# Order of the layer-norm statistics pieces in the opening schedule of the first batch

A Trainium2 kernel in raw Bass, reviewed for correctness before it was run.

## The reference

~~~python
import numpy as np
import jax
import jax.numpy as jnp
def _softmax(x, axis=-1):
    return jax.nn.softmax(x, axis=axis)
def _gelu(x):
    return jax.nn.gelu(x, approximate=True)
def _silu(x):
    return jax.nn.silu(x)
def _sigmoid(x):
    return jax.nn.sigmoid(x)
def _layernorm(x, axis=-1, eps=1e-05):
    m = jnp.mean(x, axis=axis, keepdims=True)
    v = jnp.var(x, axis=axis, keepdims=True)
    return (x - m) / jnp.sqrt(v + eps)
def _scatter_add(tgt, idx, src, axis=0):
    return tgt.at[idx].add(src)
def _segment_sum(src, seg, n):
    return jax.ops.segment_sum(src, seg, n)
kernel_name = 'mk_flamingo_gated_d2_seqx_r8_10b4d6'
def setup_inputs(seed: int=0):
    np.random.seed(seed)
    _w = jnp.asarray
    def _rec_inputs():
        import jax
        import jax.numpy as jnp
        _rk = jax.random.key(seed)
        x = 7.22e-05 + 1 * jax.random.normal(jax.random.fold_in(_rk, 1), (4, 256, 256), jnp.float32)
        _lenS = 256 - jax.random.randint(jax.random.fold_in(_rk, 7), (4,), 0, max(1, 256 // 4) + 1, jnp.int32)
        _lenS2 = 1601 - jax.random.randint(jax.random.fold_in(_rk, 8), (4,), 0, max(1, 1601 // 4) + 1, jnp.int32)
        _ctx_1024P = jax.random.normal(jax.random.fold_in(_rk, 11), (4, 16, 128), jnp.float32)
        _ctx_1024c = jax.random.dirichlet(jax.random.fold_in(_rk, 511), 0.3 * jnp.ones((16,), jnp.float32), (4, 1601))
        _ctx_1024t = jnp.einsum('bsk,bkd->bsd', _ctx_1024c, _ctx_1024P)
        _ctx_1024t = _ctx_1024t * jax.lax.rsqrt(jnp.mean(jnp.square(_ctx_1024t)) + 1e-12) * 0.953939
        ctx_1024 = -0.000673644 + 1.00013 * (_ctx_1024t + 0.3 * jax.random.normal(jax.random.fold_in(_rk, 611), (4, 1601, 128), jnp.float32))
        _validS = jnp.arange(256)[None, :] < _lenS[:, None]
        _validS2 = jnp.arange(1601)[None, :] < _lenS2[:, None]
        _causal = jnp.tril(jnp.ones((256, 256), dtype=bool))
        mask_BxS2_bf1 = jnp.ones((4, 1601), dtype=bool)
        _g = jax.random.normal(jax.random.fold_in(_rk, 9001), (2, 2), jnp.float32)
        _g = jnp.sign(_g) * jnp.maximum(jnp.abs(_g), 1.0) + (_g == 0) * 1.0
        g_xattn = _g[0]
        g_ffn = _g[1]
        return (x, ctx_1024, mask_BxS2_bf1, g_xattn, g_ffn)
    x, ctx_1024, mask_BxS2_bf1, g_xattn, g_ffn = _rec_inputs()
    def _L0_xattn_setup():
        import jax, jax.numpy as jnp
        import numpy as np
        B, S1, S2, DCA = (2, 256, 128, 16)
        QDIM, KDIM, H = (256, 128, 16)
        HD = QDIM // H
        SCALE = HD ** (-0.5)
        EPS = 1e-06
        DCA_WEIGHT = 1.0
        def _ln(t, w, b):
            m = jnp.mean(t, axis=-1, keepdims=True)
            v = jnp.var(t, axis=-1, keepdims=True)
            return (t - m) * jax.lax.rsqrt(v + EPS) * w + b
        def _attn(q, k, v):
            s = jnp.einsum('bhqd,bhkd->bhqk', q, k) * SCALE
            p = jax.nn.softmax(s, axis=-1)
            return jnp.einsum('bhqk,bhkd->bhqd', p, v)
        key = jax.random.key(seed)
        ks = jax.random.split(key, 8)
        w = lambda k, shape: jax.random.normal(k, shape, jnp.float32) * 0.02
        return {'x': jax.random.normal(ks[0], (B, S1, QDIM), jnp.float32), 'y': jax.random.normal(ks[1], (B, S2 + DCA, KDIM), jnp.float32), 'Wq': w(ks[2], (QDIM, QDIM)), 'bq': jnp.zeros((QDIM,), jnp.float32), 'Wk': w(ks[3], (KDIM, QDIM)), 'bk': jnp.zeros((QDIM,), jnp.float32), 'Wv': w(ks[4], (KDIM, QDIM)), 'bv': jnp.zeros((QDIM,), jnp.float32), 'Wkv_dca': w(ks[5], (KDIM, 2 * QDIM)), 'bkv_dca': jnp.zeros((2 * QDIM,), jnp.float32), 'qn_w': jnp.ones((HD,), jnp.float32), 'qn_b': jnp.zeros((HD,), jnp.float32), 'kn_w': jnp.ones((HD,), jnp.float32), 'kn_b': jnp.zeros((HD,), jnp.float32), 'kn_dca_w': jnp.ones((HD,), jnp.float32), 'kn_dca_b': jnp.zeros((HD,), jnp.float32), 'Wo': w(ks[6], (QDIM, QDIM)), 'bo': jnp.zeros((QDIM,), jnp.float32)}
    _L0_xattn_all = _L0_xattn_setup()
    _L0_xattn_in = {k: v for k, v in _L0_xattn_all.items() if k in ('Wq', 'bq', 'Wk', 'bk', 'Wv', 'bv', 'Wkv_dca', 'bkv_dca', 'qn_w', 'qn_b', 'kn_w', 'kn_b', 'kn_dca_w', 'kn_dca_b', 'Wo', 'bo')}
    del _L0_xattn_all
    def _L0_ffn_setup():
        import jax, jax.numpy as jnp
        import numpy as np
        B, S, EMB = (4, 256, 256)
        LAT, HID = (64, 128)
        E, K = (16, 8)
        SCALE = 2.5
        def _w(key, shape, fan_in):
            return jax.random.normal(key, shape, jnp.float32) * fan_in ** (-0.5)
        def _sqrelu(x):
            return jnp.square(jax.nn.relu(x))
        key = jax.random.key(seed)
        ks = jax.random.split(key, 11)
        return {'x': jax.random.normal(ks[0], (B, S, EMB), jnp.float32), 'sw1': _w(ks[1], (HID, EMB), EMB), 'swg': _w(ks[2], (HID, EMB), EMB), 'sw2': _w(ks[3], (EMB, HID), HID), 'rw1': _w(ks[4], (E, HID, LAT), LAT), 'rwg': _w(ks[5], (E, HID, LAT), LAT), 'rw2': _w(ks[6], (E, LAT, HID), HID), 'Wg': _w(ks[7], (E, EMB), EMB), 'Wdown': _w(ks[8], (LAT, EMB), EMB), 'Wup': _w(ks[9], (EMB, LAT), LAT), 'biases': jnp.zeros((E,), jnp.float32)}
    _L0_ffn_all = _L0_ffn_setup()
    _L0_ffn_in = {k: v for k, v in _L0_ffn_all.items() if k in ('sw1', 'swg', 'sw2', 'rw1', 'rwg', 'rw2', 'Wg', 'Wdown', 'Wup', 'biases')}
    del _L0_ffn_all
    def _L1_xattn_setup():
        import jax, jax.numpy as jnp
        import numpy as np
        N_HEADS = 16
        N_KV_HEADS = 8
        HEAD_DIM = 128
        D_TEXT = 256
        D_VISION = 128
        GROUPS = N_HEADS // N_KV_HEADS
        key = jax.random.key(seed)
        ks = jax.random.split(key, 6)
        B, T_text, T_vis = (4, 256, 72)
        text_hidden = jax.random.normal(ks[0], (B, T_text, D_TEXT), dtype=jnp.float32)
        vision_tokens = jax.random.normal(ks[1], (B, T_vis, D_VISION), dtype=jnp.float32)
        vision_mask = jnp.ones((B, T_vis), dtype=bool)
        s = 0.02
        Wq = jax.random.normal(ks[2], (D_TEXT, N_HEADS * HEAD_DIM), dtype=jnp.float32) * s
        Wk = jax.random.normal(ks[3], (D_VISION, N_KV_HEADS * HEAD_DIM), dtype=jnp.float32) * s
        Wv = jax.random.normal(ks[4], (D_VISION, N_KV_HEADS * HEAD_DIM), dtype=jnp.float32) * s
        Wo = jax.random.normal(ks[5], (N_HEADS * HEAD_DIM, D_TEXT), dtype=jnp.float32) * s
        return {'text_hidden': text_hidden, 'vision_tokens': vision_tokens, 'vision_mask': vision_mask, 'Wq': Wq, 'Wk': Wk, 'Wv': Wv, 'Wo': Wo}
    _L1_xattn_all = _L1_xattn_setup()
    _L1_xattn_in = {k: v for k, v in _L1_xattn_all.items() if k in ('Wq', 'Wk', 'Wv', 'Wo')}
    del _L1_xattn_all
    def _L1_ffn_setup():
        import jax, jax.numpy as jnp
        import numpy as np
        D_MODEL = 256
        D_EXPERT = 1024
        EPS = 1e-08
        def ternary_quant(w):
            scale = jnp.mean(jnp.abs(w)) + EPS
            q = jnp.clip(jnp.round(w / scale), -1.0, 1.0) * scale
            return w + jax.lax.stop_gradient(q - w)
        key = jax.random.key(seed)
        k_x, k_up, k_gate, k_down = jax.random.split(key, 4)
        std_in = 1.0 / np.sqrt(D_MODEL)
        std_exp = 1.0 / np.sqrt(D_EXPERT)
        return {'x': jax.random.normal(k_x, (4, 256, D_MODEL), dtype=jnp.float32), 'W_up': jax.random.normal(k_up, (D_EXPERT, D_MODEL), dtype=jnp.float32) * std_in, 'W_gate': jax.random.normal(k_gate, (D_EXPERT, D_MODEL), dtype=jnp.float32) * std_in, 'W_down': jax.random.normal(k_down, (D_MODEL, D_EXPERT), dtype=jnp.float32) * std_exp}
    _L1_ffn_all = _L1_ffn_setup()
    _L1_ffn_in = {k: v for k, v in _L1_ffn_all.items() if k in ('W_up', 'W_gate', 'W_down')}
    del _L1_ffn_all
    return {'x': x, 'ctx_1024': ctx_1024, 'mask_BxS2_bf1': mask_BxS2_bf1, 'g_xattn': g_xattn, 'g_ffn': g_ffn, 'L0_xattn_Wq': _L0_xattn_in['Wq'], 'L0_xattn_bq': _L0_xattn_in['bq'], 'L0_xattn_Wk': _L0_xattn_in['Wk'], 'L0_xattn_bk': _L0_xattn_in['bk'], 'L0_xattn_Wv': _L0_xattn_in['Wv'], 'L0_xattn_bv': _L0_xattn_in['bv'], 'L0_xattn_Wkv_dca': _L0_xattn_in['Wkv_dca'], 'L0_xattn_bkv_dca': _L0_xattn_in['bkv_dca'], 'L0_xattn_qn_w': _L0_xattn_in['qn_w'], 'L0_xattn_qn_b': _L0_xattn_in['qn_b'], 'L0_xattn_kn_w': _L0_xattn_in['kn_w'], 'L0_xattn_kn_b': _L0_xattn_in['kn_b'], 'L0_xattn_kn_dca_w': _L0_xattn_in['kn_dca_w'], 'L0_xattn_kn_dca_b': _L0_xattn_in['kn_dca_b'], 'L0_xattn_Wo': _L0_xattn_in['Wo'], 'L0_xattn_bo': _L0_xattn_in['bo'], 'L0_ffn_sw1': _L0_ffn_in['sw1'], 'L0_ffn_swg': _L0_ffn_in['swg'], 'L0_ffn_sw2': _L0_ffn_in['sw2'], 'L0_ffn_rw1': _L0_ffn_in['rw1'], 'L0_ffn_rwg': _L0_ffn_in['rwg'], 'L0_ffn_rw2': _L0_ffn_in['rw2'], 'L0_ffn_Wg': _L0_ffn_in['Wg'], 'L0_ffn_Wdown': _L0_ffn_in['Wdown'], 'L0_ffn_Wup': _L0_ffn_in['Wup'], 'L0_ffn_biases': _L0_ffn_in['biases'], 'L1_xattn_Wq': _L1_xattn_in['Wq'], 'L1_xattn_Wk': _L1_xattn_in['Wk'], 'L1_xattn_Wv': _L1_xattn_in['Wv'], 'L1_xattn_Wo': _L1_xattn_in['Wo'], 'L1_ffn_W_up': _L1_ffn_in['W_up'], 'L1_ffn_W_gate': _L1_ffn_in['W_gate'], 'L1_ffn_W_down': _L1_ffn_in['W_down']}
def reference(x, ctx_1024, mask_BxS2_bf1, g_xattn, g_ffn, L0_xattn_Wq, L0_xattn_bq, L0_xattn_Wk, L0_xattn_bk, L0_xattn_Wv, L0_xattn_bv, L0_xattn_Wkv_dca, L0_xattn_bkv_dca, L0_xattn_qn_w, L0_xattn_qn_b, L0_xattn_kn_w, L0_xattn_kn_b, L0_xattn_kn_dca_w, L0_xattn_kn_dca_b, L0_xattn_Wo, L0_xattn_bo, L0_ffn_sw1, L0_ffn_swg, L0_ffn_sw2, L0_ffn_rw1, L0_ffn_rwg, L0_ffn_rw2, L0_ffn_Wg, L0_ffn_Wdown, L0_ffn_Wup, L0_ffn_biases, L1_xattn_Wq, L1_xattn_Wk, L1_xattn_Wv, L1_xattn_Wo, L1_ffn_W_up, L1_ffn_W_gate, L1_ffn_W_down):
    import jax
    import jax.numpy as jnp
    def _L0_xattn_ref(x, y, Wq, bq, Wk, bk, Wv, bv, Wkv_dca, bkv_dca, qn_w, qn_b, kn_w, kn_b, kn_dca_w, kn_dca_b, Wo, bo):
        import jax, jax.numpy as jnp
        import numpy as np
        B, S1, S2, DCA = (2, 256, 128, 16)
        QDIM, KDIM, H = (256, 128, 16)
        HD = QDIM // H
        SCALE = HD ** (-0.5)
        EPS = 1e-06
        DCA_WEIGHT = 1.0
        def _ln(t, w, b):
            m = jnp.mean(t, axis=-1, keepdims=True)
            v = jnp.var(t, axis=-1, keepdims=True)
            return (t - m) * jax.lax.rsqrt(v + EPS) * w + b
        def _attn(q, k, v):
            s = jnp.einsum('bhqd,bhkd->bhqk', q, k) * SCALE
            p = jax.nn.softmax(s, axis=-1)
            return jnp.einsum('bhqk,bhkd->bhqd', p, v)
        b, s1, _ = x.shape
        y_dca = y[:, -DCA:, :]
        y_main = y[:, :-DCA, :]
        kv_dca = (y_dca @ Wkv_dca + bkv_dca).reshape(b, DCA, 2, H, HD)
        k_dca = _ln(kv_dca[:, :, 0], kn_dca_w, kn_dca_b)
        v_dca = kv_dca[:, :, 1]
        s2 = y_main.shape[1]
        q = _ln((x @ Wq + bq).reshape(b, s1, H, HD), qn_w, qn_b)
        kv = jnp.concatenate([y_main @ Wk + bk, y_main @ Wv + bv], axis=-1)
        kv = kv.reshape(b, s2, H, 2 * HD)
        k = _ln(kv[..., :HD], kn_w, kn_b)
        v = kv[..., HD:]
        qT = q.transpose(0, 2, 1, 3)
        ctx = _attn(qT, k.transpose(0, 2, 1, 3), v.transpose(0, 2, 1, 3))
        ctx = ctx.transpose(0, 2, 1, 3).reshape(b, s1, QDIM)
        ctx_dca = _attn(qT, k_dca.transpose(0, 2, 1, 3), v_dca.transpose(0, 2, 1, 3))
        ctx_dca = ctx_dca.transpose(0, 2, 1, 3).reshape(b, s1, QDIM)
        ctx = ctx + DCA_WEIGHT * ctx_dca
        return ctx @ Wo + bo
    def _L0_ffn_ref(x, sw1, swg, sw2, rw1, rwg, rw2, Wg, Wdown, Wup, biases):
        import jax, jax.numpy as jnp
        import numpy as np
        B, S, EMB = (4, 256, 256)
        LAT, HID = (64, 128)
        E, K = (16, 8)
        SCALE = 2.5
        def _w(key, shape, fan_in):
            return jax.random.normal(key, shape, jnp.float32) * fan_in ** (-0.5)
        def _sqrelu(x):
            return jnp.square(jax.nn.relu(x))
        b, s, d = x.shape
        x2 = x.reshape(-1, d)
        shared = x2 @ sw1.T * _sqrelu(x2 @ swg.T) @ sw2.T
        xl = x2 @ Wdown.T
        probas = jax.nn.sigmoid(x2 @ Wg.T)
        _, idx = jax.lax.top_k(probas + biases, K)
        p = jnp.take_along_axis(probas, idx, axis=-1)
        p = p / p.sum(-1, keepdims=True) * SCALE
        T = x2.shape[0]
        w_dense = jnp.zeros((T, E), x2.dtype).at[jnp.arange(T)[:, None], idx].add(p)
        acc = jnp.zeros_like(xl)
        for e in range(E):
            ye = xl @ rw1[e].T * _sqrelu(xl @ rwg[e].T) @ rw2[e].T
            acc = acc + w_dense[:, e:e + 1] * ye
        out = shared + acc @ Wup.T
        return out.reshape(b, s, d)
    def _L1_xattn_ref(text_hidden, vision_tokens, vision_mask, Wq, Wk, Wv, Wo):
        import jax, jax.numpy as jnp
        import numpy as np
        N_HEADS = 16
        N_KV_HEADS = 8
        HEAD_DIM = 128
        D_TEXT = 256
        D_VISION = 128
        GROUPS = N_HEADS // N_KV_HEADS
        B, T_text, _ = text_hidden.shape
        T_vis = vision_tokens.shape[1]
        scale = jnp.float32(np.sqrt(HEAD_DIM))
        q = (text_hidden @ Wq).reshape(B, T_text, N_HEADS, HEAD_DIM).transpose(0, 2, 1, 3)
        k = (vision_tokens @ Wk).reshape(B, T_vis, N_KV_HEADS, HEAD_DIM).transpose(0, 2, 1, 3)
        v = (vision_tokens @ Wv).reshape(B, T_vis, N_KV_HEADS, HEAD_DIM).transpose(0, 2, 1, 3)
        k = jnp.repeat(k, GROUPS, axis=1)
        v = jnp.repeat(v, GROUPS, axis=1)
        scores = jnp.einsum('bhtd,bhsd->bhts', q, k) / scale
        mask = vision_mask[:, None, None, :]
        scores = jnp.where(mask, scores, -jnp.inf)
        attn = jax.nn.softmax(scores, axis=-1)
        attn = jnp.nan_to_num(attn, nan=0.0)
        out = jnp.einsum('bhts,bhsd->bhtd', attn, v)
        out = out.transpose(0, 2, 1, 3).reshape(B, T_text, N_HEADS * HEAD_DIM)
        return out @ Wo
    def _L1_ffn_ref(x, W_up, W_gate, W_down):
        import jax, jax.numpy as jnp
        import numpy as np
        D_MODEL = 256
        D_EXPERT = 1024
        EPS = 1e-08
        def ternary_quant(w):
            scale = jnp.mean(jnp.abs(w)) + EPS
            q = jnp.clip(jnp.round(w / scale), -1.0, 1.0) * scale
            return w + jax.lax.stop_gradient(q - w)
        wu = ternary_quant(W_up)
        wg = ternary_quant(W_gate)
        wd = ternary_quant(W_down)
        up = jnp.einsum('bsd,ed->bse', x, wu)
        gate = jnp.einsum('bsd,ed->bse', x, wg)
        hidden = jax.nn.silu(up) * gate
        return jnp.einsum('bse,de->bsd', hidden, wd)
    x = x + jnp.tanh(g_xattn[0]) * _L0_xattn_ref(_layernorm(x, axis=-1), ctx_1024, L0_xattn_Wq, L0_xattn_bq, L0_xattn_Wk, L0_xattn_bk, L0_xattn_Wv, L0_xattn_bv, L0_xattn_Wkv_dca, L0_xattn_bkv_dca, L0_xattn_qn_w, L0_xattn_qn_b, L0_xattn_kn_w, L0_xattn_kn_b, L0_xattn_kn_dca_w, L0_xattn_kn_dca_b, L0_xattn_Wo, L0_xattn_bo)
    x = x + jnp.tanh(g_ffn[0]) * _L0_ffn_ref(_layernorm(x, axis=-1), L0_ffn_sw1, L0_ffn_swg, L0_ffn_sw2, L0_ffn_rw1, L0_ffn_rwg, L0_ffn_rw2, L0_ffn_Wg, L0_ffn_Wdown, L0_ffn_Wup, L0_ffn_biases)
    x = x + jnp.tanh(g_xattn[1]) * _L1_xattn_ref(_layernorm(x, axis=-1), ctx_1024, mask_BxS2_bf1, L1_xattn_Wq, L1_xattn_Wk, L1_xattn_Wv, L1_xattn_Wo)
    x = x + jnp.tanh(g_ffn[1]) * _L1_ffn_ref(_layernorm(x, axis=-1), L1_ffn_W_up, L1_ffn_W_gate, L1_ffn_W_down)
    return x
_drawn_inputs = setup_inputs
def setup_inputs(seed=0):
    import zlib
    import numpy as np
    out = dict(_drawn_inputs(seed))
    spreads = {'g_ffn': (-1.0, 0.6),
     'L0_xattn_bq': (0.0, 0.344),
     'L0_xattn_bk': (0.0, 0.1),
     'L0_xattn_bv': (0.0, 0.1),
     'L0_xattn_bkv_dca': (0.0, 0.1),
     'L0_xattn_qn_w': (1.0, 0.6),
     'L0_xattn_qn_b': (0.0, 0.362),
     'L0_xattn_kn_w': (1.0, 0.6),
     'L0_xattn_kn_b': (0.0, 0.8),
     'L0_xattn_kn_dca_w': (1.0, 0.6),
     'L0_xattn_kn_dca_b': (0.0, 0.8),
     'L0_xattn_bo': (0.0, 0.1),
     'L0_ffn_biases': (0.0, 0.1)}
    factors = {'L1_xattn_Wq': 8.0, 'L1_xattn_Wk': 8.0}
    for name, (base, spread) in spreads.items():
        noise = np.random.default_rng([zlib.crc32(name.encode()), seed]).standard_normal(out[name].shape)
        drawn = base * np.exp(spread * noise) if base else spread * noise
        out[name] = jnp.asarray(drawn.astype(out[name].dtype))
    for name, factor in factors.items():
        out[name] = (out[name] * factor).astype(out[name].dtype)
    return out
~~~

## The kernel before

This version failed with a data race:

~~~text
RaceCondition: Single-core race (core 0)
WRITE(arena) without proper synchronization with prior op READ(arena) which is Activation instruction #9, but this WRITE is only synchronized with Activation instructions through #6.
Prior Instruction I-15251 : ACT Activation wait:S[stat0]>=2 out=[dt.float32@arena_set+4352:[[52992, 128], [1, 2]]] in=[dt.float32@arena_set+4321:[[52992, 128], [2, 2]], dt.float32@arena_set+4256:[[52992, 128], [1, 1]], 1, 0] func=ActivationFunctionType.Sqrt  update:S[root0]++1
Current Instruction I-10214 : DVE BNStatsAggregate wait:S[dve_own]>=5 out=[dt.float32@arena_set+4320:[[52992, 128], [1, 2]]] in=[dt.float32@arena_set+4272:[[52992, 128], [1, 6]]]  update:S[stat0]++1
~~~

Parts that the change does not touch are left out, as marked.

~~~python
from contextlib import ExitStack
import concourse.bass as bass
from concourse import mybir
F32 = mybir.dt.float32
BF16 = mybir.dt.bfloat16
U8 = mybir.dt.uint8
I32 = mybir.dt.int32
ALU = mybir.AluOpType
ACT = mybir.ActivationFunctionType
AX = mybir.AxisListType
B, S, D, KD = 4, 256, 256, 128
S2, NDCA = 1601, 16
NMAIN = S2 - NDCA
NKT = 13
TAIL = S2 - 12 * 128
TMAIN = NMAIN - 12 * 128
H = 16
NT = B * S // 128
E = 16
NG = B * 8
SCALE1 = 1.0 / float(128.0 ** 0.5)
NEG = 1e30
HALF = 801
INS = ["x", "ctxT", "ctxk", "mrow", "mcol", "mtail", "gates", "wk0", "wv0", "wo0", "bo0", "prm",
       "sw1T", "swgT", "sw2T", "rw1T", "rwgT", "rw2T", "WgT", "WdT", "WuT", "bias_e",
       "wqT1", "wkT1", "wvT1", "wo1", "wup", "wgate", "wdown", "ident", "seld", "rsel"]
AHEAD0, LEAD0, LAG0, NP = 16, 19, 3, 8
LEAD1, LAG1, NR = 6, 3, 4
NF = 3
STEPPED = ((1, 0), (1, 1), (1, 2))
def chain(*gens):
    for g in gens:
        if g is not None:
            yield from g
class Plan:
    def __init__(self):
        self.slot, self.fills = {}, [0] * 8
        self.norms, self.rowed = [], set()
        self.main, self.ffn = [], []
        self.stage0()
        self.stage1()
        self.stage2()
        self.stage3()
    def fill(self, bank, *piece):
        self.slot[piece] = (bank, self.fills[bank])
        self.fills[bank] += 1
    def norm(self, to, turn, b):
        if turn:
            assert len(self.norms) == 4 * (turn - 1) + b
            self.norms.append((turn, b))
        if turn or b == 0:
            to.append(("ln1", turn, b))
            yield
        if (turn, b) in STEPPED:
            for part in range(4):
                to.append(("nr", turn, b, part))
                yield
        to.append(("ln2", turn, b))
        yield
        if turn == 2:
            yield
        self.fill(7, "ln", turn, b)
        to.append(("ln3", turn, b))
        yield
    def stage0(self):
        to = self.main
        ring, known, rowed, bank_of = [0], set(), set(), {}
        def piece(*p, bank=None):
            if bank is not None:
                self.fill(bank, *p)
            to.append(p)
        def first_batch(bank, qs):
            def keys(kt):
                piece("kv", 0, kt, bank=bank())
            def turned(hf, c):
                piece("kt", 0, hf, c, bank=bank())
            def slot_of(p, c):
                piece("kr", 0, p, c, bank=bank())
                if c == 3:
                    known.add((0, p))
            for kt in range(6):
                keys(kt)
                if kt == 3:
                    piece("sq", 0, 0)
                if kt == 4:
                    piece("ln1", 0, 1)
                yield
            piece("ss", 0, 0)
            next(qs)
            for kt in (6, 7):
                keys(kt)
                yield
            piece("sq", 0, 1)
            piece("sqrt", 0, 0)
            keys(8)
            next(qs)
            yield
            keys(9)
            piece("ss", 0, 1)
            yield
            piece("scale", 0, 1)
            next(qs)
            keys(10)
            yield
            keys(11)
            piece("sqrt", 0, 1)
            piece("sq", 0, 2)
            next(qs)
            yield
            turned(0, 0)
            keys(12)
            piece("scale", 0, 2)
            yield
            next(qs)
            keys(13)
            piece("ss", 0, 2)
            piece("sq", 0, 3)
            yield
            piece("ksplit", 0, 0, 0)
            piece("sqrt", 0, 2)
            turned(0, 1)
            yield
            piece("cl", 2)
            for _ in qs:
                yield
            piece("scale", 0, 3)
            piece("sq", 0, 4)
            piece("ksplit", 0, 0, 1)
            yield
            piece("ss", 0, 3)
            piece("sqrt", 0, 3)
            turned(0, 2)
            slot_of(0, 0)
            yield
            piece("ss", 0, 4)
            piece("ksplit", 0, 0, 2)
            piece("scale", 0, 4)
            slot_of(1, 0)
            yield
            piece("sqrt", 0, 4)
            piece("lr", 0, 1)
            turned(0, 3)
            slot_of(0, 1)
            yield
            piece("scale", 0, 0)
            piece("ksplit", 0, 0, 3)
            slot_of(1, 1)
            yield
            piece("qt", 0, bank=bank())
            slot_of(0, 2)
            yield
            piece("qsplit", 0)
            for t in (2, 3):
                piece("ln1", 0, t)
                piece("lr", 0, t)
            slot_of(1, 2)
            yield
            slot_of(0, 3)
            slot_of(1, 3)
            yield
            piece("qr", 0, 0, bank=bank())
            yield
            piece("bvt", bank=bank())
            yield
            piece("qr", 0, 2, bank=bank())
            yield
            for p in (2, 3):
                for c in range(4):
                    slot_of(p, c)
                    yield
            piece("bvo", bank=bank())
            yield
            for c in range(4):
                turned(1, c)
                yield
                piece("ksplit", 0, 1, c)
            yield
            yield from handed(0, 1)
        def handed(b, hf):
            for p in (4 * hf, 4 * hf + 2):
                piece("kd", b, hf, p // 2 % 2)
                piece("qr", b, p, bank=bank_of[b]())
                yield
            piece("kd", b, hf, 2)
            yield
            piece("kd", b, hf, 3)
            known.update((b, p) for p in range(4 * hf, 4 * hf + 4))
            yield
        def prep(b, banks):
            def bank():
                ring[0] += 1
                return banks[(ring[0] - 1) % len(banks)]
            bank_of[b] = bank
            def queries():
                yield from self.norm(to, 0, b)
                for t in range(2):
                    piece("q", b, t, bank=bank())
                    yield
            qs = queries()
            if b == 0:
                yield from first_batch(bank, qs)
                return
            for kt in range(NKT + 1):
                piece("kv", b, kt, bank=bank())
                if kt in (3, 7, 11, 13):
                    piece("sq", b, kt // 4)
                    yield
                    piece("ss", b, kt // 4)
                yield
                if kt in (5, 7, 10, 12, 13):
                    next(qs, None)
            if b + 2 < B:
                piece("cl", b + 2)
            for _ in qs:
                yield
            piece("sq", b, 4)
            yield
            piece("ss", b, 4)
            yield
            yield
            for part in range(4):
                piece("nw", b, part)
                yield
            for r in range(5):
                piece("scale", b, r)
                yield
            piece("qt", b, bank=bank())
            yield
            piece("qsplit", b)
            yield
            for hf in range(2):
                for c in range(4):
                    piece("kt", b, hf, c, bank=bank())
                    yield
                    piece("ksplit", b, hf, c)
                yield
                yield from handed(b, hf)
        early_banks = [0, 1, 2, 3, 7]
        preps = {0: prep(0, early_banks)}
        ntile = [0]
        def maxima(g):
            b, qd = g // 4, g % 4
            while (b, 2 * qd + 1) not in known:
                next(preps[b])
            for v in range(4):
                for c in range(3):
                    for r in range(2):
                        piece("mx", g, 4 * r + v, c, bank=4 + r)
                        yield
            for r in range(2):
                piece("mt", g, r, bank=4 + r)
                yield
            piece("mm", g)
            yield
            yield
            piece("mneg", g, bank=5)
            yield
            piece("mrow", g)
            rowed.add(g)
        def finish(g):
            piece("oA", g)
            yield
            piece("oB", g, bank=7)
            yield
            if g % 4 == 3:
                piece("oC", g // 4, bank=7)
                yield
                piece("oD", g // 4, bank=7)
                yield
                yield from self.norm(to, 1, g // 4)
        mxs = chain(*[maxima(g) for g in range(16)])
        og, paced = iter(()), [0]
        def early():
            for _ in range(3):
                yield
            piece("w1ld")
            for _ in range(4):
                yield
            piece("wold")
            yield
            piece("sel")
            yield
            yield from routed(to, 0, 3)
        def routed(to, ch, bank):
            for k in (2, 1, 0):
                self.fill(bank, "x2", ch, k)
                to.append(("x2", ch, k))
                yield
                if k == 2:
                    self.fill(bank, "rt", ch)
# ... lines 291 to 600 left out
def program(nc, a, out):
    root = ExitStack()
    with root:
        T, V, A, G, SP = nc.tensor, nc.vector, nc.scalar, nc.gpsimd, nc.sync
# ... lines 605 to 607 left out
        def sem(name):
            return root.enter_context(nc.semaphore(name))
# ... lines 610 to 618 left out
        arena = root.enter_context(nc.sbuf_tensor("arena", [128, 207 * 256], F32))
# ... lines 620 to 641 left out
        BK = [root.enter_context(nc.psum_tensor(f"BK{i}", [128, 512], F32)) for i in range(8)]
# ... lines 643 to 655 left out
        KB = 1024
# ... lines 657 to 677 left out
        Q = sb("Q", [128, 2, 8, 256], BF16, L0b)
# ... lines 679 to 743 left out
        MK = Region(kst1_at, q_end - 16 * KB)
# ... lines 745 to 753 left out
        SM = Region(p0_at + 16 * KB, 81 * KB)
# ... lines 755 to 799 left out
        rowd = [nc.dram_tensor(f"rowd{i}", (16, 128), BF16, kind="Internal").ap() for i in range(2)]
# ... lines 801 to 1309 left out
        def vector_main():
# ... lines 1311 to 1320 left out
            for piece in plan.main:
                kind, arg = piece[0], piece[1:]
                i, n = slot.get(piece, (None, None))
                if kind == "ln3" and arg[0] == 2:
                    dve_norm_low(arg[1])
                elif kind == "ln1":
                    dve_norm_stats(*arg)
                elif kind == "nr":
# ... lines 1329 to 1639 left out
        def scalar_main():
            for piece in plan.main:
                kind, arg = piece[0], piece[1:]
                i, n = slot.get(piece, (None, None))
                if kind == "lr" or kind == "ln1" and arg not in STEPPED and (arg[0] or arg[1] == 0):
                    act_norm_root(*arg)
                elif kind == "ln3":
# ... lines 1647 to 2137 left out
        def vector_ffn():
            V.tensor_tensor(gs[:, :], tg[:, 3:4], sc[:, 2:3], ALU.mult).then_inc(gs_done, 1)
            for piece in plan.ffn:
                kind, arg = piece[0], piece[1:]
                i, n = slot.get(piece, (None, None))
                if kind == "ln1":
                    dve_norm_stats(*arg)
                elif kind == "ln2":
# ... lines 2146 to 2178 left out
        def scalar_ffn():
            for piece in plan.ffn:
                kind, arg = piece[0], piece[1:]
                if kind == "ln1":
                    act_norm_root(*arg)
                elif kind == "ln3":
# ... lines 2185 to 2244 left out
def layout(i):
# ... lines 2246 to 2259 left out
    def col(w):
        return np.tile(w, 8)
# ... lines 2262 to 2305 left out
def kernel(**inputs):
# ... lines 2307 to 2312 left out
    for name in INS:
        v = laid[name]
        arrays[f"in_{name}"] = v
        aps[name] = nc.dram_tensor(f"in_{name}", v.shape, _mybir.dt.from_np(v.dtype), kind="ExternalInput").ap()
    out = nc.dram_tensor("out_0", (4, 256, 256), _mybir.dt.float32, kind="ExternalOutput").ap()
# ... lines 2318 to 2321 left out
~~~

## The change

The plan computes layer-norm statistics for the first block's input ahead of time, so that later batches start at the normalising step. The edit places the statistics of batch 1 directly after those of batch 0, once the first key sums of squares have been scheduled. VectorE then produces turn-0 statistics in batch order, the order in which ScalarE's roots count `stat0`. Every other piece keeps its place, bank and pacing.

~~~diff
--- before.py
+++ after.py
@@ -81,13 +81,12 @@
             for kt in range(6):
                 keys(kt)
                 if kt == 3:
                     piece("sq", 0, 0)
-                if kt == 4:
-                    piece("ln1", 0, 1)
                 yield
             piece("ss", 0, 0)
             next(qs)
+            piece("ln1", 0, 1)
             for kt in (6, 7):
                 keys(kt)
                 yield
             piece("sq", 0, 1)
~~~

## The check

The check is the build for the chip, then a run in the instruction-level simulator with its race detector on. The run must end, and the outputs must be finite and agree with the reference within bounds. The ways it can end:

A. it passes
B. a data race: two accesses to the same memory (SBUF, PSUM or DRAM) that nothing orders, a PSUM bank conflict among them
C. a semaphore race: a wait that different increments can meet, or an increment or clear that is not ordered with a wait and can change what the wait sees
D. deadlock or hang: instructions wait on each other for ever, whether the build finds the cycle, the simulator stops, or the run times out
E. NaN or inf turns up in an output or on the way
F. wrong values: finite, but they differ from the reference by more than the check allows
G. a read of memory that was never written or still holds another tile's data, or an access out of bounds
H. the build refuses the kernel: no space, an operand or instruction that the hardware rules do not allow, or a check of the builder such as low-precision accumulation
I. the chip stops the program with an error

## The review, before the run

**What the old race says.** The Sqrt waits `S[stat0]>=2` and reads words 4321 and 4323, the variances of two tiles. The write that clashes is a `BNStatsAggregate` into 4320–4321, which itself raises `stat0`. That write should have been one of the two increments releasing the Sqrt, so two other increments came first.

In the old plan, `piece("ln1", 0, 1)` stood at `kt == 4`. `("ln1", 0, 0)` came only from the first `next(qs)`, after `ss`. VectorE therefore ran batch 1 first and raised `stat0` to 2. ScalarE skips `ln1` for (0,1), because its test ends in `(arg[0] or arg[1] == 0)`. Its first root is batch 0's, and batch 1's counts released it.

**New order, traced.** The first `next(qs)` enters `norm(to, 0, 0)`, appends `("ln1", 0, 0)` and yields. `piece("ln1", 0, 1)` follows immediately. VectorE now raises `stat0` as follows:
- Batch 0 brings it to 1 and 2, and batch 1 to 3 and 4.
- The later loop `for t in (2, 3)` brings it to 6 and 8.

ScalarE runs its roots in the order (0,0), `lr` (0,1), `lr` (0,2), `lr` (0,3). The wait for 2 now covers both aggregates of batch 0. One in-order engine makes these increments, so no other increment can meet the wait first.

**Slots.** Batch 1's aggregates may run while batch 0's Sqrt is reading, so a shared slot would race again.
- `norm` emits `ln1` for turn 0 only when `b == 0`, and `first_batch` emits the other three early.
- The means and roots of batches 2 and 3 must therefore survive until their own `ln2`, which requires a slot per batch.
- The addresses fit this. From 4272 to 4320 is 48 words, or eight tiles of six statistics, and the Sqrt takes only the pair starting at 4320.

Batch 1 should therefore write 4324–4327.

**Same-engine order.** The Trainium skill's page "VectorE: DVE Perf Modes" says the pipeline drain does not make a same-engine read-after-write safe. The aggregate carries a `dve_own` wait for this. Its threshold must follow the new emission order. The body of `dve_norm_stats` is hidden, but a running count is the likely form, since the plan drives the emission.

**Root epsilon.** The Sqrt's bias word 4256 was read in the failing run with no race on that read.

**Deadlock.** `lr` (0,1) comes much later, after `sqrt` (0,4), and needs count 4 from VectorE pieces that stand earlier in the plan. The moved piece needs batch 1 of `x`, which the old order needed even sooner. No new cycle appears.

**Banks and pacing.** `ln1` takes no bank, and the edit neither adds nor removes a `yield`. The ring of `[0, 1, 2, 3, 7]`, every `fill` index and the interleaving with `maxima` are unchanged. No assertion is affected, since the one in `norm` applies only when `turn` is nonzero.

**Rest of the opening schedule.** `qs` is advanced five times: `ln1`, `ln2`, `ln3`, and two `q`. `scale` (0,1) standing before `sqrt` (0,1) looks odd. However, `scale` (0,r) follows `sqrt` (0,r−1) for r = 1 to 4, and `scale` (0,0) follows `sqrt` (0,4) just before `qt`. That is consistent if scale index 0 is the queries. Each `turned(0, c)` also follows `scale` (0,c+1).

**Numerics.** The arithmetic, dtypes and shapes are untouched. Batch 0's root now reads variances that have been written.

**Least trust.** The old run stopped near ScalarE's ninth instruction, so it proved nothing about the later schedule. The hand-interleaved remainder of `first_batch`, especially the separated `lr` (0,1) and the early `ksplit` and `kr` pieces, could hide a second ordering fault. Nothing visible shows one.

Chances: A 77%, B 9%, C 3%, D 4%, E 1%, F 3%, G 1%, H 1%, I 1%.

Forecast: A

## The result

The version deadlocked.

~~~text
DeadlockException: Deadlock detected!
simulate(): machine quiescent with 33 timeline(s) still parked — deadlock:
  core 0 I-10296: parked on SemWait { wait: SyncWait { sync_type: semaphore, id: 104, ant_name: Some("full4"), wait_mode: sem_ge_imm, wait_value: Some(1), wait_reg: None }, receive_overhead_ns: 7 }
  core 0 I-10298: parked on DeviceAcquire { device: Engine { engine: DVE, component: WAIT_STAGE }, role: OTHER, parts: DeviceParts { mask: 65535, mode: 0 } }
  core 0 I-10300: parked on DeviceAcquire { device: Engine { engine: DVE, component: WAIT_STAGE }, role: OTHER, parts: DeviceParts { mask: 65535, mode: 0 } }
  core 0 I-10302: parked on DeviceAcquire { device: Engine { engine: DVE, component: WAIT_STAGE }, role: OTHER, parts: DeviceParts { mask: 65535, mode: 0 } }
  core 0 I-10304: parked on DeviceAcquire { device: Engine { engine: DVE, component: WAIT_STAGE }, role: OTHER, parts: DeviceParts { mask: 65535, mode: 0 } }
  core 0 I-10306: parked on DeviceAcquire { device: Engine { engine: DVE, component: WAIT_STAGE }, role: OTHER, parts: DeviceParts { mask: 65535, mode: 0 } }
  core 0 I-10308: parked on DeviceAcquire { device: Engine { engine: DVE, component: WAIT_STAGE }, role: OTHER, parts: DeviceParts { mask: 65535, mode: 0 } }
  core 0 I-10310: parked on DeviceAcquire { device: Engine { engine: DVE, component: WAIT_STAGE }, role: OTHER, parts: DeviceParts { mask: 65535, mode: 0 } }
  core 0 I-10312: parked on DeviceAcquire { device: Engine { engine: DVE, component: WAIT_STAGE }, role: OTHER, parts: DeviceParts { mask: 65535, mode: 0 } }
  core 0 I-10320: parked on DeviceAcquire { device: Engine { engine: DVE, component: ISSUE_QUEUE }, role: OTHER, parts: DeviceParts { mask: 65535, mode: 0 } }
  core 0 I-15333: parked on SemWait { wait: SyncWait { sync_type: semaphore, id: 107, ant_name: Some("full7"), wait_mode: sem_ge_imm, wait_value: Some(7), wait_reg: None }, receive_overhead_ns: 8 }
  core 0 I-15335: parked on DeviceAcquire { device: Engine { engine: Activation, component: WAIT_STAGE }, role: OTHER, parts: DeviceParts { mask: 65535, mode: 0 } }
  core 0 I-15337: parked on DeviceAcquire { device: Engine { engine: Activation, component: WAIT_STAGE }, role: OTHER, parts: DeviceParts { mask: 65535, mode: 0 } }
  core 0 I-15339: parked on DeviceAcquire { device: Engine { engine: Activation, component: WAIT_STAGE }, role: OTHER, parts: DeviceParts { mask: 65535, mode: 0 } }
  core 0 I-15341: parked on DeviceAcquire { device: Engine { engine: Activation, component: WAIT_ST
~~~

## The repair

A later version passed the same check. Against the failing version:

~~~diff
--- before.py
+++ after.py
@@ -149,21 +149,21 @@
             slot_of(0, 2)
             yield
             piece("qsplit", 0)
             for t in (2, 3):
                 piece("ln1", 0, t)
                 piece("lr", 0, t)
             slot_of(1, 2)
             yield
             slot_of(0, 3)
+            yield
+            piece("qr", 0, 0, bank=bank())
             slot_of(1, 3)
-            yield
-            piece("qr", 0, 0, bank=bank())
             yield
             piece("bvt", bank=bank())
             yield
             piece("qr", 0, 2, bank=bank())
             yield
             for p in (2, 3):
                 for c in range(4):
                     slot_of(p, c)
                     yield
~~~

## Why

The fault is not in the two lines that the change moves. It stands in `first_batch` in both versions: batch 0's first maxima are released before the queries they need are in the plan.

**The gate.** `maxima(0)` has b = 0 and qd = 0. It runs `while (b, 2 * qd + 1) not in known: next(preps[b])`, so it waits for (0, 1). In `first_batch`, `slot_of` does `known.add((0, p))` as soon as c is 3, right after the key piece `kr` and whether or not the query piece has been emitted. The failing order is:

1. `slot_of(0, 3)`
2. `slot_of(1, 3)`, which adds (0, 1)
3. `yield`
4. `piece("qr", 0, 0, bank=bank())`

In the printed code `preps[0]` is stepped from the `while` in `maxima`, so at that `yield` control returns there. The test is now false, and `("mx", 0, 0, 0)` is appended with bank 4. `("qr", 0, 0)` comes later. The other path, `handed`, emits its `kd` and `qr` pieces first and only then calls `known.update`.

**The message, counted.** With `early_banks = [0, 1, 2, 3, 7]`, every fifth `bank()` call gives bank 7. Its fills in order are:

- key 4
- key 9
- the fill of `ln` (0, 0), at the third `next(qs)`
- key 12
- `slot_of(0, 0)`
- `qt`
- `qr` (0, 0)

`qr` (0, 0) is the 30th `bank()` call and the seventh fill of bank 7. ScalarE is parked on `full7` for 7, which is this piece. VectorE is parked on `full4` for 1. Bank 4 is not in `early_banks`, and its first printed fill is `("mx", 0, 0, 0)`.

**The cycle.** In plan order the tensor engine meets `mx` first and `qr` (0, 0) after it.

- Its `mx` needs the query rows that ScalarE copies out after `qr` (0, 0).
- ScalarE waits for the fill of `qr` (0, 0), which is behind `mx` in the tensor engine's own order.

VectorE waits for the fill of `mx` and is held up by the same stall.

**What the change did.** The previous run's race message did not come back, and this run stops at a different place. The moved `ln1` takes no bank and no `yield`, so the order of `mx` and `qr` is the same in both versions. The earlier run stopped at the race before it could show the hang.

**The repair.** Moving `piece("qr", 0, 0, bank=bank())` above `slot_of(1, 3)` means (0, 1) enters `known` only after the query piece is in the plan. Every `mx` of group 0 then follows it. This cures the order and hides nothing from the check.

The number of yields stays the same; one is moved so that it stands between `slot_of(0, 3)` and `qr`. The two `bank()` calls trade places, so `qr` (0, 0) gets bank 3 and `slot_of(1, 3)` gets bank 7. Later ring positions are unchanged. Group 1 needed no change: it waits for (0, 3), which is added after `qr` (0, 2).

**Not settled.** The message is cut off before any tensor-engine entry, and the tensor engine's waits and the loop that drives `mxs` are among the lines left out. That `mx` waits for the copied queries is inferred from the two parked counts, from the order in `handed`, and from the repair. Whether more than one `mx` precedes `qr` (0, 0) is also open.

## On a chip

The fault would very likely hang a chip too (not run): the cycle lies in the kernel's own instruction order and waits. The skill's page "PSUM — Partial Sum Buffer" says matmuls start and complete in program order, and its page "Debugging Trainium Hangs" names unsatisfiable semaphore waits as a cause of hangs.

## The review in hindsight

The review was right that the move orders batch 0's increments of `stat0` first; the old race message did not recur. It then wrote that "the interleaving with `maxima` are unchanged" and counted that as safe. Unchanged does not mean correct, and the review itself says the old run "proved nothing about the later schedule".

Its Deadlock paragraph follows the moved piece and the root `lr` (0,1) that waits for it, and no other piece. It named the remainder of `first_batch` and the `kr` pieces as least trusted, yet closed with "Nothing visible shows one" and gave D 4%.

The evidence was printed. `slot_of` adds (0, p) to `known` at c = 3, `maxima` starts on (0, 1), and `("qr", 0, 0)` comes after the `yield` that follows `slot_of(1, 3)`. `handed` puts `known.update` after its `qr` pieces. Comparing the two paths would have shown, before any run, that `mx` can be scheduled ahead of its query piece.

## What to carry to other kernels

When a run stops at an early fault, a fix for that fault can expose instructions that have never run, so trace the later schedule as if it were new. In a planner built from generators, check at each `yield` which consumer the readiness set has just released, and whether every operand's producer piece is already in the list. Where two paths feed one readiness set, compare what each has emitted when it marks an entry ready. In a deadlock message, count fills per bank to turn a parked semaphore value into a named piece.
